# A change to a kernel

A Trainium2 kernel in raw Bass. Each change is traced through the code before it is run; then its result is given, and at the end why.

## The inputs

From the reference program:

~~~python
kernel_name = 'mk_gnn_resnorm_d2_gnn_r32_9633d2'
~~~

The reference program's inputs, by name, type and shape:

~~~text
x: float32 [3125, 16]
src: int32 [100000]
dst: int32 [100000]
L0_gnn_W1: float32 [64, 32]
L0_gnn_b1: float32 [64]
L0_gnn_W2: float32 [16, 64]
L0_gnn_b2: float32 [16]
L1_gnn_W1: float32 [16, 32]
L1_gnn_b1: float32 [32]
L1_gnn_gamma: float32 [32]
L1_gnn_beta: float32 [32]
L1_gnn_W2: float32 [32, 16]
L1_gnn_b2: float32 [16]
~~~

## The kernel

This version passes the check below. Parts that the changes do not touch are left out, as marked.

~~~python
import concourse.bass as bass
from concourse import mybir
from contextlib import ExitStack
import math
F32 = mybir.dt.float32
BF16 = mybir.dt.bfloat16
F16 = mybir.dt.float16
I32 = mybir.dt.int32
ALU = mybir.AluOpType
ACT = mybir.ActivationFunctionType
AX = mybir.AxisListType
SP = mybir.EngineType.SP
DVE = mybir.EngineType.DVE
P = 128
N_NODES = 3125
N_EDGES = 100000
D = 16
HID0 = 64
HID1 = 32
LO = 8
NB = -(-(N_NODES + 1) // LO)
NT = -(-NB // P)
TAIL = NB - (NT - 1) * P
PAD = N_NODES
QLO = 64
NQ = -(-(NB * LO) // QLO)
G = 4
NCH = -(-N_EDGES // (P * G)) * G
NG = NCH // G
RT = -(-NCH // P)
HG = 16
LN_EPS = 1e-5
WG = 32
WH = 16
NH = 2 * NG
LANES = 128
NHI = -(-NB * LO // LANES)
NKEY = NHI * WH
NA = NB * LO + WH
NBLK = 7
BLK = -(-NB * LO // NBLK)
WROW = 2 * HID0 + D
SPLIT = 3
PIECES = 8
KSRC = 6 * D
KDST = SPLIT * WG
YS = PIECES * D // 2
FROW = YS + D
NPAIR = NG // 2
SLOTS = 4
TURNS = NPAIR // SLOTS
GP = 2
FRING = 16
MAX_COUNT = 256
BASES_ARE_NODES = "a base is the smallest destination of its edges, made even, or zero: a node's number"
KR = (N_NODES - (NT - 1) * P * LO) // LO
def gnn(nc, x, src, dst, w0_in, b0_in, w0_out, b0_out, w1, b1, gamma, beta, w2, b2, consts, out):
    with ExitStack() as ctx:
        def sb(name, shape, dt=F32):
            return ctx.enter_context(nc.sbuf_tensor(name, shape, dt))
        def sem(name):
            return ctx.enter_context(nc.semaphore(name))
        cst = sb("cst", [P, 2 * P + 1 + D + SPLIT + NKEY])
        ident = cst[:, 0:P]
        same_unit = cst[:, P:2 * P]
        lane32 = cst[:, 2 * P:2 * P + 1]
        same_feat = cst[:, 2 * P + 1:2 * P + 1 + D]
        part_of = cst[:, 2 * P + 1 + D:2 * P + 1 + D + SPLIT]
        iota_k = cst[:, 2 * P + 1 + D + SPLIT:]
        iota_b = iota_k[:, 0:NB]
        ones_col = iota_k[:, 1:2]
        h_base_i = sb("h_base_i", [P, 4], I32)
# ... lines 73 to 83 left out
        iota_h = sb("iota_h", [P, NKEY], F16)
# ... lines 85 to 102 left out
        x_n = sb("x_n", [P, NT * LO, D])
# ... lines 104 to 118 left out
        def esb(name, shape, dt=F32):
            size = (2 if dt in (BF16, F16) else 4) * math.prod(shape[1:])
            words[stage] = words.get(stage, 0) + -(-size // 64) * 16
            return stage.enter_context(nc.sbuf_tensor(name, shape, dt))
# ... lines 123 to 131 left out
        node_i = esb("node_i", [P, 2, NCH], I32)
        a_f = esb("a_f", [P, 2, NCH])
        b_f = esb("b_f", [P, 2, NCH])
# ... lines 135 to 142 left out
        part_i = esb("part_i", [P, 2, NCH], I32)
        q_bf = esb("q_bf", [P, 2, NCH], BF16)
        p_bf = esb("p_bf", [P, 2, NCH], BF16)
# ... lines 146 to 148 left out
        tab = esb("tab", [P, NT, LO, 2 * D])
        w_proj = esb("w_proj", [P, LO, 2 * HID0])
        xa = esb("xa", [P, NB])
        w_f32 = esb("w_f32", [P, 2 * HID0])
        w_parts = esb("w_parts", [P, SPLIT, 2 * HID0], BF16)
        rel_rows = esb("rel_rows", [P, 2, G * P], BF16)
        f_tab = esb("f_tab", [P, NT * LO, FROW])
        x_rest = esb("x_rest", [P, NT * LO, D])
        w_table = esb("w_table", [P, SPLIT, NT * LO, WROW], BF16)
        w_proj_f = esb("w_proj_f", [P, NT * LO, 2 * HID0])
        stage.close()
        bias_rep = esb("bias_rep", [P, G * 4, D])
        idx_stage = esb("idx_stage", [P, 2, 2, G], I32)
        g_xy = esb("g_xy", [P, 2, G, 2, 2 * D])
        xT = esb("xT", [64, 2, G * P])
# ... lines 164 to 173 left out
        RING = 4
# ... lines 175 to 203 left out
        hist_d = nc.dram_tensor("hist_d", (2, NQ * QLO), F32, kind="Internal").ap()
        table = [nc.dram_tensor(f"table{k}", (NB * LO, w), F32, kind="Internal").ap()
                 for k, w in enumerate((2 * D, D, D))]
        f_table = nc.dram_tensor("f_table", (NB * LO, FROW), F32, kind="Internal").ap()
        w_rows = nc.dram_tensor("w_rows", (SPLIT, NB * LO + WG, WROW), BF16, kind="Internal").ap()
        dst_d = nc.dram_tensor("dst_d", (NCH * P,), BF16, kind="Internal").ap()
        g_base_d = nc.dram_tensor("g_base_d", (NG,), I32, kind="Internal").ap()
        h_base_d = nc.dram_tensor("h_base_d", (NH,), I32, kind="Internal").ap()
        banks = [ctx.enter_context(nc.psum_tensor(f"bank{i}", [P, 512], F32)) for i in range(8)]
# ... lines 213 to 219 left out
        nodes_in = sem("nodes_in")
        padded = sem("padded")
# ... lines 222 to 227 left out
        xp_ready = sem("xp_ready")
# ... lines 229 to 232 left out
        dve_general = sem("dve_general")
        idx_rows = sem("idx_rows")
        idx_cols = sem("idx_cols")
        parts = sem("parts")
# ... lines 237 to 245 left out
        tab_out = [sem(f"tab_out{k}") for k in range(3)]
# ... lines 247 to 290 left out
        proj_out = sem("proj_out")
# ... lines 292 to 325 left out
        n_loads = {}
        PROJ_OUT = 16 * (2 * SPLIT + 1)
        block = ctx.enter_context(nc.Block())
        @block.sync
        def _(sync):
            def load(dst_ap, src_ap, which=None):
                which = which or loaded
                n_loads[which] = n_loads.get(which, 0) + 16
                nc.sync.dma_start(dst_ap, src_ap).then_inc(which, 16)
            m = (NT - 1) * P * LO
            left = N_NODES - m - KR * LO
            sync.wait_ge(padded, 1)
            full = N_EDGES // P
            for s, e in enumerate((src, dst)):
# ... lines 340 to 390 left out
            sync.wait_ge(hist_sb, 1)
            nc.sync.dma_start(hist_d.rearrange("s (p q) -> p s q", q=QLO), hist[:, :, :]).then_inc(hist_out, 16)
            sync.wait_ge(hist_out, 16)
            for s in range(2):
# ... lines 395 to 398 left out
                nc.sync.dma_start(cnt[KR:KR + 1, s, NT - 1, 0:left],
                                  hist_d[s, m + KR * LO:N_NODES].rearrange("(b a) -> b a", b=1)).then_inc(hist_in, 16)
            def store_table(k, tile):
                sync.wait_ge(tab_ready[k], 1 if k else 2)
                nc.sync.dma_start(table[k][0:m, :].rearrange("(t b a) f -> b t (a f)", b=P, a=LO),
                                  tile[:, 0:NT - 1, :]).then_inc(tab_out[k], 16)
                nc.sync.dma_start(table[k][m:NB * LO, :].rearrange("(b a) f -> b (a f)", a=LO),
                                  tile[0:TAIL, NT - 1, :]).then_inc(tab_out[k], 16)
            sync.wait_ge(tab_ready[0], 1)
            ft = f_tab[:, :, :].rearrange("p (t a) f -> p t (a f)", a=LO)
            nc.sync.dma_start(f_table[0:m, :].rearrange("(t b a) f -> b t (a f)", b=P, a=LO), ft[:, 0:NT - 1, :]).then_inc(f_tab_out, 16)
            nc.sync.dma_start(f_table[m:NB * LO, :].rearrange("(b a) f -> b (a f)", a=LO), ft[0:TAIL, NT - 1, :]).then_inc(f_tab_out, 16)
            sync.wait_ge(proj_sb, 1)
            for k in range(SPLIT):
                wt = w_table[:, k, :, :].rearrange("p (t a) f -> p t (a f)", a=LO)
                nc.sync.dma_start(w_rows[k, 0:m, :].rearrange("(t b a) f -> b t (a f)", b=P, a=LO), wt[:, 0:NT - 1, :]).then_inc(proj_out, 16)
                nc.sync.dma_start(w_rows[k, m:NB * LO, :].rearrange("(b a) f -> b (a f)", a=LO), wt[0:TAIL, NT - 1, :]).then_inc(proj_out, 16)
            nc.sync.dma_start(w_rows[:, NB * LO:NB * LO + WG, :].rearrange("k n f -> n k f"),
                              no_rows[:, :].unsqueeze(1).to_broadcast([WG, SPLIT, WROW])).then_inc(proj_out, 16)
            store_table(0, tab[:, :, :, :].rearrange("p t a f -> p t (a f)"))
            sync.wait_ge(proj_out, PROJ_OUT)
            sync.wait_ge(rel_out, 16)
            sync.wait_ge(flag_ready, 1)
            fast = sync.value_load(flag[0:1, 0:1], min_val=0, max_val=1)
            with sync.If(fast > 0):
                def windows(i, slots):
                    n = 2 * len(slots)
                    _, bases = nc.values_load_multi_w_load_instructions(
                        g_base[0:1, bass.ds(i * (2 * SLOTS) + GP, n)], engines=(SP,), min_val=0, max_val=NB * LO - 1,
                        skip_runtime_bounds_check_because=BASES_ARE_NODES)
                    for q in range(n):
                        sync.wait_ge(f_front, i * (2 * SLOTS) + q + 1)
                        sync.nop(nofuse=True)
                        nc.sync.dma_start(f_win[0:KDST, q, :], w_rows[:, bass.ds(bases[q], WG), :]).then_inc(f_in[q], 16)
                        nc.sync.dma_start(f_dst[0:KDST, q, :],
                                          dst_d[bass.ds(i * (2 * SLOTS * G * P) + q * G * P, G * P)].unsqueeze(0)
                                          .to_broadcast([KDST, G * P])).then_inc(f_in[q], 16)
                with sync.Fori(0, TURNS) as i:
                    windows(i, range(SLOTS))
                windows(TURNS, range(NPAIR - TURNS * SLOTS))
            for k in (1, 2):
                store_table(k, y_n[:, :, :].rearrange("p (t a) f -> p t (a f)", a=LO))
                with sync.If(fast > 0):
                    sync.wait_ge(tab_out[k], 32)
                    nc.sync.dma_start(y_hl[:, 0:NHI - 1, :],
                                      table[k][0:(NHI - 1) * LANES, :].rearrange("(h l) f -> l h f", l=LANES)).then_inc(hl_in[k - 1], 16)
                    nc.sync.dma_start(y_hl[0:NB * LO - (NHI - 1) * LANES, NHI - 1, :],
# ... lines 446 to 454 left out
            sync.wait_ge(stored, 48)
        @block.gpsimd
        def _(pool):
            for tile in (x_n, w_proj, cnt, w_hid, w_ref, w1_diag, w2_diag):
                ins = nc.gpsimd.memset(tile[tuple(slice(None) for _ in tile.shape)], 0.0)
            ins.then_inc(padded_pool, 1)
            part_t = w_table[:, :, :, 0:2 * HID0]
            pool.wait_ge(win_w, 2 * NT)
            for t in range(NT):
                w = min(P, NB - t * P)
                k = slice(t * LO, (t + 1) * LO)
                nc.gpsimd.tensor_tensor(w_proj_f[0:w, k, :], w_proj_f[0:w, k, :], part_t[0:w, 0, k, :], ALU.subtract).then_inc(pool_step, 1)
                pool.wait_ge(pool_step, 3 * t + 1)
                nc.gpsimd.tensor_copy(part_t[0:w, 1, k, :], w_proj_f[0:w, k, :]).then_inc(pool_step, 1)
                pool.wait_ge(pool_step, 3 * t + 2)
                nc.gpsimd.tensor_tensor(part_t[0:w, 2, k, :], w_proj_f[0:w, k, :], part_t[0:w, 1, k, :], ALU.subtract).then_inc(pool_step, 1)
            pool.wait_ge(pool_step, 3 * NT)
            nc.gpsimd.memset(no_rows[:, :], 0.0).then_inc(parts_ready, 1)
            pool.wait_ge(parts, 1)
            pool.wait_ge(f_tab_out, 32)
            pool.wait_ge(tab_out[0], 32)
            pool.wait_ge(flag_ready, 1)
            fast = pool.value_load(flag[0:1, 0:1], min_val=0, max_val=1)
            with pool.If(fast > 0):
                for _ in range(SLOTS):
                    pool.sem_inc(f_free, 1)
                def gather(i, m):
                    j = i * SLOTS + m
                    pool.wait_ge(f_free, j + 1)
                    nc.gpsimd.tensor_copy(f_stage[:, m, :], node_i[:, 0, bass.ds(j * (2 * G), 2 * G)]).then_inc(f_staged, 1)
                    pool.wait_ge(f_staged, j + 1)
                    pool.nop(nofuse=True)
                    for c in range(2 * G):
                        nc.gpsimd.indirect_dma_start(
                            out=f_rows[:, m, c, 0:FROW], out_offset=None, in_=f_table,
                            in_offset=bass.IndirectOffsetOnAxis(ap=f_stage[:, m, c:c + 1], axis=0)
                        ).then_inc(f_gath[m], 16)
# ... lines 492 to 497 left out
                pool.wait_ge(dst_added, 1)
                nc.gpsimd.memset(counts_f[:, shares[0][0]:shares[0][1]], 0.0).then_inc(zeroed, 1)
                for _ in range(8):
                    pool.sem_inc(c_lo, 1)
                with pool.Fori(0, NH // 8) as i:
                    pool.wait_ge(c_lo, i * 8 + 8)
                    pool.nop(nofuse=True)
                    nc.gpsimd.tensor_copy(lo_stage[:, :], lo_f[:, bass.ds(i * 16, 16)]).then_inc(c_los, 1)
                    pool.wait_ge(c_los, i + 1)
                    pool.nop(nofuse=True)
                    for r in range(8):
                        pool.wait_ge(c_ps, i * 8 + r + 1)
                        pool.nop(nofuse=True)
                        nc.gpsimd.tensor_scalar(oh_lo[:, r, 0, :], iota_k[:, 0:LANES], lo_stage[:, 2 * r:2 * r + 1], None,
                                                ALU.is_equal).then_inc(c_lo, 1)
            with pool.Else():
                for u in range(2):
                    pool.sem_inc(g_free_dve, 1)
                with pool.Fori(0, NG // 2) as i:
                    for u in range(2):
                        pool.wait_ge(turned, 2 * i + u + 1)
                        nc.gpsimd.tensor_copy(idx_stage[:, u, :, :],
                                              node_i[:, :, bass.ds(i * (2 * G) + u * G, G)]).then_inc(staged, 1)
                        pool.wait_ge(staged, 2 * i + u + 1)
                        pool.nop(nofuse=True)
# ... lines 523 to 530 left out
                for k in range(2):
                    pool.wait_ge(tab_out[k + 1], 32)
                    for u in range(2):
                        pool.sem_inc(l_free[k], 1)
                    with pool.Fori(0, NG // 2) as i:
                        for u in range(2):
                            pool.wait_ge(l_free[k], 2 * i + u + 1)
                            nc.gpsimd.tensor_copy(idx_stage[:, u, 0, :],
                                                  node_i[:, 0, bass.ds(i * (2 * G) + u * G, G)]).then_inc(l_staged[k], 1)
                            pool.wait_ge(l_staged[k], 2 * i + u + 1)
                            pool.nop(nofuse=True)
# ... lines 542 to 547 left out
        def _(act):
            def front(n, u):
                act.wait_ge(turned, 2 * n + u + 1)
                nc.scalar.activation(xT[:, u, :], p_tr[u][0:64, :], ACT.Copy).then_inc(x_ready, 1)
                act.wait_ge(pre_ready, 2 * n + u - 1)
                nc.scalar.activation(hidT[:, u, :], p_hid[u][:, :], ACT.Relu,
                                     bias=bias_hid[:, 0:1]).then_inc(hid_ready, 1)
# ... lines 555 to 564 left out
            act.wait_ge(deg_ready, 1)
            nc.scalar.activation(dinv[:, :, :], dinv[:, :, :], ACT.Sqrt).then_inc(deg_root, 1)
            act.wait_ge(loaded, n_loads[loaded])
            act.wait_ge(flag_ready, 1)
            act.wait_ge(proj_out, PROJ_OUT)
            act.wait_ge(f_tab_out, 32)
            act.wait_ge(tab_out[0], 32)
            fast = act.value_load(flag[0:1, 0:1], min_val=0, max_val=1)
            def clear_counts(k):
                a, b = shares[k]
                nc.scalar.activation(counts_f[:, a:b], zeros[:, 0:1].to_broadcast([P, b - a]), ACT.Copy).then_inc(zeroed, 1)
            def rows_out(i, m):
                j = i * SLOTS + m
                for gg in range(2):
                    act.wait_ge(f_turned, j * 2 + gg + 1)
                    turned_b = p_tr[gg][:, 0:G * P // 2].bitcast(BF16)
                    nc.scalar.activation(f_xT[0:KSRC, gg, :], turned_b[0:KSRC, :], ACT.Copy)
                    nc.scalar.activation(f_ohT[KSRC:P, 2 * (m % SLOTS) + gg, :], turned_b[KSRC:P, :], ACT.Copy).then_inc(f_xready, 1)
# ... lines 583 to 601 left out
                for m in range(NPAIR - TURNS * SLOTS):
                    fast_front(TURNS, m, TURNS * SLOTS + m + 1 < NPAIR)
                act.wait_ge(acc_ready[3], 1)
                act.wait_ge(dst_added, 1)
                clear_counts(1)
            with act.Else():
                with act.Fori(0, NG // 2) as i:
                    front(i + 1, 0)
                    front(i + 1, 1)
            def root(k):
                act.wait_ge(root_in[k], 1)
                nc.scalar.activation(st[:, 2, :], st[:, 2, :], ACT.Sqrt).then_inc(root_out[k], 1)
            def build_counts():
                clear_counts(2)
                def counts_out(i):
                    for r in range(8):
                        act.wait_ge(c_ps, i * 8 + r + 9)
                        act.nop(nofuse=True)
                        act.wait_ge(c_added, i * 8 + r + 1)
                        nc.scalar.activation(cnt_stage[:, r % 4, :], banks[r][:, 0:NKEY], ACT.Copy).then_inc(c_sb, 1)
                with act.Fori(0, NH // 8) as i:
                    counts_out(i)
            def product(k):
                with act.If(fast > 0):
                    if k == 0:
                        build_counts()
                    for blk in range(1, NBLK, 2):
                        act.wait_ge(sp_ps[k], blk + 1)
                        nc.scalar.activation(agg3[:, blk * BLK:(blk + 1) * BLK], banks[blk][0:3 * D, 0:BLK],
                                             ACT.Copy).then_inc(sp_act[k], 1)
# ... lines 632 to 642 left out
        def _(vec):
            counted = {dve: 0, dve_fast: 0, dve_general: 0}
            def step(ins, at=None, on=dve):
                counted[on] += 1
                ins.then_inc(on, 1)
                vec.wait_ge(on, counted[on] if at is None else at[0] * at[1] + counted[on])
            def tick(ins, on):
                counted[on] += 1
                ins.then_inc(on, 1)
            def settle(on, at=None):
                vec.wait_ge(on, counted[on] if at is None else at[0] * at[1] + counted[on])
            V = nc.vector
            def cover(tiles):
                for tile, value in tiles:
                    ins = V.memset(tile[tuple(slice(None) for _ in tile.shape)], value)
                return ins
            cover(((rows_i, PAD), (dst_rows, PAD))).then_inc(padded, 1)
            cover(((zeros, 0.0), (ones3, 1.0), (g_base, 0), (f_win, 0.0), (viol, 0.0), (tab, 0.0), (f_tab, 0.0),
                   (s_n, 0.0))).then_inc(padded, 1)
            vec.wait_ge(padded, 2)
            vec.wait_ge(idx_in, n_loads[idx_in])
            V.tensor_copy(rows_f[:, :, :, :], rows_i[:, :, :, :]).then_inc(idx_rows, 1)
            step(V.tensor_copy(iota_q[:, :, :], iota_b[:, 0:QLO].unsqueeze(2).to_broadcast([P, QLO, HG])))
# ... lines 666 to 682 left out
            V.tensor_tensor(rel_rows[0:halves, :, :], dr, g_base_f[0:halves, :].unsqueeze(2).to_broadcast([halves, 2, G * P]),
                            ALU.subtract).then_inc(rel_ready, 1)
            vec.wait_ge(idx_cols, 1)
            for s in range(2):
                for t in range(2):
                    w = min(4 * P, NCH - t * 4 * P)
                    ins = V.tensor_copy(node_i[:, s, t * 4 * P:t * 4 * P + w], banks[1 + 2 * s + t][:, 0:w])
            ins.then_inc(q_ready, 1)
            vec.wait_ge(q_ready, 1)
            def part_of_node(mask, shift, to):
                if shift is None:
                    step(V.tensor_scalar(part_i[:, :, :], node_i[:, :, :], mask, None, ALU.bitwise_and))
                else:
                    step(V.tensor_scalar(part_i[:, :, :], node_i[:, :, :], shift, None, ALU.logical_shift_right))
                step(V.tensor_copy(to[:, :, :], part_i[:, :, :]))
            part_of_node(QLO - 1, None, q_bf)
            part_of_node(None, 6, p_bf)
            vec.wait_ge(nodes_in, n_loads[nodes_in])
            pieces = f_tab[:, :, 0:YS].bitcast(BF16)
            step(V.tensor_copy(pieces[:, :, 0:D], x_n[:, :, :]))
            step(V.tensor_tensor(x_rest[:, :, :], x_n[:, :, :], pieces[:, :, 0:D], ALU.subtract))
            step(V.tensor_copy(pieces[:, :, D:2 * D], x_rest[:, :, :]))
            step(V.tensor_tensor(pieces[:, :, 2 * D:3 * D], x_rest[:, :, :], pieces[:, :, D:2 * D], ALU.subtract))
            V.tensor_copy(pieces[:, :, 3 * D:6 * D], pieces[:, :, 0:3 * D])
            V.tensor_copy(pieces[:, :, 6 * D:8 * D], pieces[:, :, 0:2 * D])
            step(V.tensor_copy(w_parts[:, 0, :], w_f32[:, :]))
            step(V.tensor_tensor(w_f32[:, :], w_f32[:, :], w_parts[:, 0, :], ALU.subtract))
            step(V.tensor_copy(w_parts[:, 1, :], w_f32[:, :]))
            step(V.tensor_tensor(w_parts[:, 2, :], w_f32[:, :], w_parts[:, 1, :], ALU.subtract))
            step(V.tensor_scalar(w_all[:, :], w_parts[:, 0, :], part_of[:, 0:1], None, ALU.mult))
            for r in (1, 2):
                step(V.scalar_tensor_tensor(w_all[:, :], w_parts[:, r, :], part_of[:, r:r + 1], w_all[:, :], ALU.mult, ALU.add))
            step(V.tensor_copy(f_win[KDST:P, :, 0:2 * HID0], w_all[KDST:P, :].unsqueeze(1).to_broadcast([P - KDST, 2 * SLOTS, 2 * HID0])))
            with vec.Fori(0, NCH // HG) as i:
                for s in range(2):
                    vec.wait_ge(hist_used[s], i + 1)
                    V.tensor_tensor(oh_q[:, s, :, :], q_bf[:, s, bass.ds(i * HG, HG)].unsqueeze(1).to_broadcast([P, QLO, HG]),
                                    iota_q[:, :, :], ALU.is_equal)
                    V.tensor_tensor(oh_p[:, s, :, :], p_bf[:, s, bass.ds(i * HG, HG)].unsqueeze(1).to_broadcast([P, NQ, HG]),
                                    iota_q[:, 0:NQ, :], ALU.is_equal).then_inc(oh_hist[s], 1)
            vec.wait_ge(hist_done, 1)
            V.tensor_copy(hist[:, :, :], misc[0:NQ, 0:2 * QLO].rearrange("p (s q) -> p s q", s=2)).then_inc(hist_sb, 1)
            part_of_node(LO - 1, None, a_f)
            part_of_node(None, 3, b_f)
            step(V.tensor_scalar(part_i[:, 0, :], node_i[:, 0, :], LANES - 1, None, ALU.bitwise_and))
            step(V.tensor_copy(lo_f[:, :], part_i[:, 0, :]))
            step(V.tensor_scalar(part_i[:, 0, :], node_i[:, 0, :], 7, None, ALU.logical_shift_right))
            vec.wait_ge(base_in, 32)
            step(V.tensor_tensor(dst_rel[:, :].rearrange("p (h c) -> p h c", c=2),
                                 node_i[:, 1, :].rearrange("p (h c) -> p h c", c=2),
                                 h_base[:, :].unsqueeze(2).to_broadcast([P, NH, 2]), ALU.subtract))
            step(V.scalar_tensor_tensor(key_f[:, :], part_i[:, 0, :], float(WH), dst_rel[:, :], ALU.mult, ALU.add))
            V.tensor_tensor(dst_rel[:, :].rearrange("p (g c) -> p g c", c=G),
                            node_i[:, 1, :].rearrange("p (g c) -> p g c", c=G),
                            g_base[:, GP:].unsqueeze(2).to_broadcast([P, NG, G]), ALU.subtract)
            V.tensor_copy(iota_h[:, :], iota_k).then_inc(parts, 1)
            vec.wait_ge(hist_in, 96)
            c2 = cnt[:, :, :, :].rearrange("p s t a -> p s (t a)")
            step(V.tensor_reduce(viol[:, 6:7], c2[:, 1, :], AX.X, ALU.max))
            step(V.tensor_scalar(viol[:, 6:7], viol[:, 6:7], MAX_COUNT + 0.5, None, ALU.is_ge))
            V.tensor_reduce(viol[:, 7:8], viol[:, 0:7], AX.X, ALU.add).then_inc(viol_ready, 1)
            step(V.tensor_tensor(dinv[:, 0, :], c2[:, 0, :], c2[:, 1, :], ALU.add))
            V.tensor_scalar(dinv[:, 0, :], dinv[:, 0, :], 1e-5, None, ALU.max)
            V.tensor_scalar(dinv[:, 1, :], c2[:, 1, :], 1.0, None, ALU.add).then_inc(deg_ready, 1)
            vec.wait_ge(deg_root, 1)
# ... lines 748 to 750 left out
            y_f = f_tab[:, :, YS:FROW]
            V.tensor_tensor(y_f, x_n[:, :, :], d0, ALU.mult).then_inc(tab_ready[0], 1)
            vec.wait_ge(tab_ready[0], 1)
            part_y = w_table[:, :, :, 2 * HID0:]
# ... lines 755 to 757 left out
            vec.wait_ge(parts_ready, 1)
            V.tensor_tensor(part_y[:, 2, :, :], x_rest[:, :, :], part_y[:, 1, :, :], ALU.subtract).then_inc(proj_sb, 1)
            tabv = tab[:, :, :, :].rearrange("p t a f -> p (t a) f")
            V.tensor_copy(tabv[:, :, 0:D], x_n[:, :, :])
# ... lines 762 to 764 left out
            vec.wait_ge(flag_ready, 1)
            vec.wait_ge(loaded, n_loads[loaded])
            step(V.tensor_copy(b3_b[:, 0, :], b3_f[:, :]))
            step(V.tensor_tensor(b3_r[:, :], b3_f[:, :], b3_b[:, 0, :], ALU.subtract))
# ... lines 769 to 771 left out
            for r in (1, 2):
                step(V.scalar_tensor_tensor(b3_b[:, 0, :], b3_b[:, r, :], ident[0:3, r:r + 1], b3_b[:, 0, :], ALU.mult, ALU.add))
            V.tensor_copy(bias3[:, :].rearrange("p (c f) -> p c f", f=D),
                          b3_b[:, 0, :].unsqueeze(1).to_broadcast([3, 4 * G, D])).then_inc(w_ready, 1)
            vec.wait_ge(proj_out, PROJ_OUT)
            vec.wait_ge(f_tab_out, 32)
            vec.wait_ge(tab_out[0], 32)
            fast = vec.value_load(flag[0:1, 0:1], min_val=0, max_val=1)
            def bcast(t):
                return t.unsqueeze(2).to_broadcast([P, G * 2, D])
            def reflect(n, u, at):
                vec.wait_ge(ref_ready, 2 * n + u - 1)
                ins = V.tensor_tensor(v[:, :, :], p_ref[u][:, 0:G * 2 * D].rearrange("p (c f) -> p c f", f=D),
# ... lines 785 to 816 left out
            def one_hots(n, r0, sides, chunk, ready, used):
                for c in range(G):
                    for s in sides:
                        r = r0 % RING
                        vec.wait_ge(used, n + r0)
                        V.tensor_scalar(oh_b[:, r, :], iota_b, b_f[:, s, bass.ds(chunk + c, 1)], None,
                                        ALU.is_equal).then_inc(ready, 1)
                        r0 += 1
                return r0
            def fb(t):
                return t.unsqueeze(2).to_broadcast([P, 4 * G, D])
            def dst_one_hots(i, m, gg):
                q, turn = 2 * (m % SLOTS) + gg, i + m // SLOTS
                vec.wait_ge(f_in[q], turn * 32 + 32)
                V.tensor_scalar(f_ohT[0:KDST, q, :], f_dst[0:KDST, q, :], lane32[0:KDST, :], None, ALU.is_equal).then_inc(f_ohdt, 1)
            def add_window(j, w, gg, base):
                vec.wait_ge(f_wadd, j * 2 + gg + 1)
                k = 2 * (1 - w) + gg
                V.tensor_tensor(acc_dst[:, bass.ds(base, WG)], acc_dst[:, bass.ds(base, WG)],
                                misc[0:D, k * WG:(k + 1) * WG], ALU.add).then_inc(f_wadd, 1)
            def src_one_hot(j, m, c):
                vec.wait_ge(f_ohu, j * (2 * G) + c + 1)
                V.tensor_scalar(f_ohb[:, (m * 2 * G + c) % FRING, :], iota_b, b_f[:, 0, bass.ds(j * (2 * G) + c, 1)], None,
                                ALU.is_equal).then_inc(f_oh, 1)
            def fast_pair(i, m, ahead, bases, at):
# ... lines 842 to 871 left out
                V.tensor_tensor(f_z[:, :, 1, :], f_rows[:, m, :, YS:YS + D], prod2[:, :, 0, :], ALU.subtract)
                V.tensor_tensor(f_z[:, :, 0, :], f_rows[:, m, :, YS + D:YS + 2 * D], prod2[:, :, 1, :], ALU.subtract).then_inc(f_free, 1)
                src_one_hot(j, m, 4)
                vec.wait_ge(f_free, j + SLOTS + 1)
# ... lines 876 to 898 left out
            def add_bases(i, n):
                _, bases = nc.values_load_multi_w_load_instructions(
                    g_base[0:1, bass.ds(i * (2 * SLOTS), n)], engines=(DVE,), min_val=0, max_val=NB * LO - 1,
                    skip_runtime_bounds_check_because=BASES_ARE_NODES)
                return bases
            def half_one_hots(i, r):
                h = i * 8 + r
                vec.wait_ge(c_ps, h + 5)
                for c in range(2):
                    V.tensor_scalar(oh_key[:, r % 4, c, :], iota_h[:, :], key_f[:, bass.ds(h * 2 + c, 1)], None,
                                    ALU.is_equal)
                V.tensor_scalar(oh_lo[:, r % 8, 1, :], iota_h[:, 0:LANES], lo_f[:, bass.ds(h * 2 + 1, 1)], None,
                                ALU.is_equal).then_inc(c_key, 1)
            def half_bases(i):
                _, bases = nc.values_load_multi_w_load_instructions(
                    h_base[0:1, bass.ds(i * 8, 8)], engines=(DVE,), min_val=0, max_val=NB * LO - 1,
                    skip_runtime_bounds_check_because=BASES_ARE_NODES)
                return bases
            def half_add(i, r, base):
                h = i * 8 + r
                vec.wait_ge(c_sb, h + 9)
                vec.wait_ge(c_added, h + 4)
                V.tensor_tensor(counts[:, :, bass.ds(base, WH)], counts[:, :, bass.ds(base, WH)],
                                cnt_stage[:, r % 4, :].rearrange("p (h d) -> p h d", d=WH), ALU.add).then_inc(c_added, 1)
            def nodes_from(bank, on):
                w = (NT - 1) * LO
                V.tensor_copy(s_n[:, 0:w, :], bank[:, 0:w * D].rearrange("p (c f) -> p c f", f=D))
                step(V.tensor_copy(s_n[0:TAIL, w:w + LO, :],
                                   bank[0:TAIL, w * D:(w + LO) * D].rearrange("p (c f) -> p c f", f=D)), on=on)
            def to_nodes(k):
                vec.wait_ge(acc_ready[k], 1)
                V.tensor_copy(al[:, :], acc[:, 0:NB]).then_inc(al_ready[k], 1)
                vec.wait_ge(nl_ready[k], 1)
                nodes_from(misc, dve_general)
            FSP = 9
            SPG = 13
# ... lines 935 to 964 left out
                V.tensor_tensor(s_n[:, 0:w, :], s_n[:, 0:w, :], p_ref[0][:, 0:w * D].rearrange("p (c f) -> p c f", f=D), ALU.add)
                V.tensor_tensor(s_n[0:TAIL, w:w + LO, :], s_n[0:TAIL, w:w + LO, :],
                                p_ref[0][0:TAIL, w * D:(w + LO) * D].rearrange("p (c f) -> p c f", f=D),
                                ALU.add).then_inc(dst_added, 1)
                vec.wait_ge(dst_added, 1)
            with vec.Else():
                step(V.tensor_copy(bias_rep[:, :, :].rearrange("p (g s) f -> p g (s f)", s=2),
                                   bias_ref[:, :, :].rearrange("p s f -> p (s f)").unsqueeze(1).to_broadcast([P, 2 * G, 2 * D])), on=dve_general)
                before = counted[dve_general]
                with vec.Fori(0, NG // 2) as i:
                    for u in range(2):
                        chunk = i * (2 * G) + u * G
                        reflect(i + 1, u, (i, 2 * SPG, chunk))
# ... lines 978 to 981 left out
            def nbc(t):
                return t.unsqueeze(2).to_broadcast([P, NT * LO, D])
            def layer_norm(k, to, last=None):
                step(V.tensor_reduce(st[:, 0, :], s_n[:, :, :], AX.X, ALU.add))
                step(V.tensor_scalar(st[:, 1, :], st[:, 0, :], 1.0 / D, None, ALU.mult))
# ... lines 987 to 1037 left out
            def product(k):
# ... lines 1039 to 1041 left out
                step(V.tensor_copy(y3[:, :, 1, :], r_hl[:, :, :]), on=dve_fast)
                V.tensor_tensor(y3[:, :, 2, :], r_hl[:, :, :], y3[:, :, 1, :], ALU.subtract).then_inc(y3_ready[k], 1)
                if k == 0:
                    build_counts()
# ... lines 1046 to 1050 left out
            def sum_over_edges(k):
                with vec.If(fast > 0):
                    product(k)
                with vec.Else():
                    aggregate(k)
                    to_nodes(k + 1)
# ... lines 1057 to 1065 left out
            def zero_padding(t):
                for a in range(N_NODES - (NB - 1) * LO, LO):
                    r = (a - 4) * HID1
                    ins = V.memset(t[r:r + HID1, 1, NB - 1:NB], 0.0)
                step(ins)
# ... lines 1071 to 1101 left out
        def _(pe):
            M = nc.tensor.matmul
# ... lines 1104 to 1109 left out
            ins.then_inc(idx_cols, 1)
            pe.wait_ge(nodes_in, n_loads[nodes_in])
            for t in range(NT):
                w = min(P, NB - t * P)
# ... lines 1114 to 1139 left out
            def turn(i, m):
                slot, time = m % SLOTS, i + m // SLOTS
                pe.wait_ge(f_gath[slot], time * (16 * 2 * G) + 16 * 2 * G)
                pe.nop(nofuse=True)
                for gg in range(2):
                    out_b = p_tr[gg][:, 0:G * P // 2].bitcast(BF16)
                    for c in range(G):
                        ins = nc.tensor.transpose(out_b[:, c * P:(c + 1) * P],
                                                  f_rows[:, slot, gg * G + c, 0:YS].bitcast(BF16), ident_b[:, :])
                    ins.then_inc(f_turned, 1)
# ... lines 1150 to 1167 left out
            def reflections(j, w, c):
                if c == 0:
                    M(p_ref[w][:, 0:4 * G * D], ones3[:, :], bias3[:, :], start=True, stop=False, skip_group_check=True)
                if c % G == 0:
                    pe.wait_ge(f_relu, j * 2 + c // G + 1)
                ins = M(p_ref[w][:, c * 2 * D:(c + 1) * 2 * D], f_hid[:, c // G, (c % G) * P:(c % G + 1) * P], w_ref[:, :],
                        start=False, stop=(c == 2 * G - 1), skip_group_check=True)
                if c == 2 * G - 1:
                    ins.then_inc(f_ref, 1)
            def scatter_windows(j, w):
                pe.wait_ge(f_mready, j + 1)
                for gg in range(2):
                    k = 2 * w + gg
                    for c in range(gg * G, gg * G + G):
                        ins = M(misc[0:D, k * WG:(k + 1) * WG], f_msg[:, w, 2 * c + 1, :], f_ohd[:, w, c, :],
                                start=(c % G == 0), stop=(c % G == G - 1))
                ins.then_inc(f_winps, 1)
            def scatter_chunk(j, m, c):
                pe.wait_ge(f_oh, j * (2 * G) + c + 1)
                M(acc[:, 0:NB], f_m8[:, m % 2, c, :, :].rearrange("p a f -> p (a f)"), f_ohb[:, (m * 2 * G + c) % FRING, :],
                  start=False, stop=False, skip_group_check=True).then_inc(f_ohu, 1)
            def count_half(i, r):
                h = i * 8 + r
                pe.wait_ge(c_sb, h + 1)
                pe.wait_ge(c_lo, h + 9)
                pe.wait_ge(c_key, h + 1)
                for c in range(2):
                    ins = M(banks[r][:, 0:NKEY], oh_lo[:, r, c, :], oh_key[:, r % 4, c, :], start=(c == 0), stop=(c == 1))
                ins.then_inc(c_ps, 1)
            def front(n, u):
                pe.wait_ge(gathered[u], n * (16 * 2 * G))
                pe.nop(nofuse=True)
                for c in range(G):
                    ins = nc.tensor.transpose(p_tr[u][0:64, c * P:(c + 1) * P],
                                              g_xy[:, u, c, :, :].rearrange("p s f -> p (s f)"), ident)
                ins.then_inc(turned, 1)
                pe.wait_ge(x_ready, 2 * n + u - 1)
                M(p_hid[u][:, :], w_hid[:, :], xT[:, u, :], start=True, stop=True).then_inc(pre_ready, 1)
                pe.wait_ge(v_taken, 2 * n + u - 1)
                pe.wait_ge(hid_ready, 2 * n + u - 1)
                for c in range(G):
                    ins = M(p_ref[u][:, c * 2 * D:(c + 1) * 2 * D], hidT[:, u, c * P:(c + 1) * P], w_ref[:, :],
                            start=True, stop=True)
                ins.then_inc(ref_ready, 1)
            def scatter(n, u, i):
                pe.wait_ge(m_ready, 2 * n + u - 1)
                for c in range(2 * G):
                    k = u * 2 * G + c
                    r = k % RING
                    pe.wait_ge(oh_ready, i * (2 * 2 * G) + k + 1)
                    ins = M(acc[:, 0:NB], m8[:, u, c, :, :].rearrange("p a f -> p (a f)"), oh_b[:, r, :],
                            start=False, stop=False, skip_group_check=True)
                    ins.then_inc(oh_used, 1)
            def clear():
                return M(acc[:, 0:NB], zeros[:, :], iota_b, start=True, stop=False, skip_group_check=True)
            def close(k):
                M(acc[:, 0:NB], zeros[:, :], iota_b, start=False, stop=True, skip_group_check=True).then_inc(acc_ready[k], 1)
            def to_tiles(bank, src_t, done):
                for t in range(NT):
                    w = min(P, NB - t * P)
                    ins = nc.tensor.transpose(bank[0:w, t * P:(t + 1) * P], src_t[:, t * P:t * P + w], ident)
                ins.then_inc(done, 1)
# ... lines 1230 to 1244 left out
                def front_and_scatter(i, m, ahead=True):
                    j = i * SLOTS + m
                    fast_front(i, m, ahead)
                    scatter_windows(j - 2, m % 2)
                    for c in range(2 * G):
                        scatter_chunk(j - 2, m - 2, c)
                        reflections(j, m % 2, c)
# ... lines 1252 to 1307 left out
            def build_counts():
                for _ in range(8):
                    pe.sem_inc(c_ps, 1)
                    pe.sem_inc(c_sb, 1)
                with pe.Fori(0, NH // 8) as i:
                    for r in range(8):
                        count_half(i, r)
# ... lines 1315 to 1333 left out
            def sum_over_edges(k):
                with pe.If(fast > 0):
                    product(k)
                with pe.Else():
                    aggregate(k)
                    pe.wait_ge(al_ready[k + 1], 1)
                    to_tiles(misc, al, nl_ready[k + 1])
# ... lines 1341 to 1361 left out
def kernel(**inputs):
# ... lines 1363 to 1365 left out
    from concourse.bass_utils import run_bass_kernel_spmd as _run
    nc = _bacc.Bacc("TRN2", target_bir_lowering=False, num_devices=1)
    lane = _np.arange(P)
    shape_consts = _np.concatenate([
        _np.eye(P), lane[:, None] % HID1 == lane[None, :] % HID1, lane[:, None] % 32,
        lane[:, None] % D == _np.arange(D)[None, :],
        lane[:, None] // (SPLIT * D) == _np.arange(SPLIT)[None, :], _np.tile(_np.arange(NKEY), (P, 1)),
    ], axis=1, dtype=_np.float32)
    given = {
        "x": inputs["x"], "src": inputs["src"], "dst": inputs["dst"],
        "w0_in": _np.asarray(inputs["L0_gnn_W1"]).T, "b0_in": inputs["L0_gnn_b1"],
        "w0_out": _np.asarray(inputs["L0_gnn_W2"]).T, "b0_out": inputs["L0_gnn_b2"],
        "w1": inputs["L1_gnn_W1"], "b1": inputs["L1_gnn_b1"], "gamma": inputs["L1_gnn_gamma"],
        "beta": inputs["L1_gnn_beta"], "w2": inputs["L1_gnn_W2"], "b2": inputs["L1_gnn_b2"],
# ... lines 1380 to 1382 left out
    for name, a in given.items():
        a = _np.ascontiguousarray(a)
        arrays[f"in_{name}"] = a
        args.append(nc.dram_tensor(f"in_{name}", a.shape, _mybir.dt.from_np(a.dtype), kind="ExternalInput").ap())
    args.append(nc.dram_tensor("out_0", (N_NODES, D), F32, kind="ExternalOutput").ap())
# ... lines 1388 to 1391 left out
~~~

## The check

Each version is built for the chip and then run in the instruction-level simulator with its race detector on. The run must end, and the outputs must be finite and agree with the reference within bounds. A version can fail by a data race, a semaphore race, a deadlock, NaN or inf, wrong values, a read of memory that it has not written, or a refusal by the build. The simulator fills memory that was never written with NaN and refuses most reads of bytes that still belong to an earlier tile. The race detector takes semaphore waits and drains, with what follows from them, as order. Queue order serves between TensorE's matmuls and transposes, except in the row-tile case below; on another engine it does not order a compute instruction's write after an earlier compute instruction's read, whatever the distance. It also counts as data races, when nothing orders them, two engines on one PSUM bank and 32-partition quadrant, reads included; two matmuls from different row tiles of one tiling mode into one bank and quadrant; and two Pool instructions in which different Q7 cores both read or both write the same 16 partitions, the cores being counted from each operand's start partition. A wait on an engine's compute instruction covers its earlier compute instructions. Most reads of SBUF or PSUM bytes last written under another tensor's name are refused, padding included.

## Change 1, to the kernel above

~~~diff
--- before.py
+++ after.py
@@ -31,11 +31,12 @@
 HG = 16
 LN_EPS = 1e-5
 WG = 32
-WH = 16
+WH = 14
 NH = 2 * NG
 LANES = 128
 NHI = -(-NB * LO // LANES)
 NKEY = NHI * WH
+NIOTA = max(NB, NKEY)
 NA = NB * LO + WH
 NBLK = 7
 BLK = -(-NB * LO // NBLK)
@@ -60,7 +61,7 @@
             return ctx.enter_context(nc.sbuf_tensor(name, shape, dt))
         def sem(name):
             return ctx.enter_context(nc.semaphore(name))
-        cst = sb("cst", [P, 2 * P + 1 + D + SPLIT + NKEY])
+        cst = sb("cst", [P, 2 * P + 1 + D + SPLIT + NIOTA])
         ident = cst[:, 0:P]
         same_unit = cst[:, P:2 * P]
         lane32 = cst[:, 2 * P:2 * P + 1]
@@ -154,6 +155,7 @@
         rel_rows = esb("rel_rows", [P, 2, G * P], BF16)
         f_tab = esb("f_tab", [P, NT * LO, FROW])
         x_rest = esb("x_rest", [P, NT * LO, D])
+        xp_rest = esb("xp_rest", [P, NT * LO, D])
         w_table = esb("w_table", [P, SPLIT, NT * LO, WROW], BF16)
         w_proj_f = esb("w_proj_f", [P, NT * LO, 2 * HID0])
         stage.close()
@@ -404,6 +406,7 @@
                                   tile[:, 0:NT - 1, :]).then_inc(tab_out[k], 16)
                 nc.sync.dma_start(table[k][m:NB * LO, :].rearrange("(b a) f -> b (a f)", a=LO),
                                   tile[0:TAIL, NT - 1, :]).then_inc(tab_out[k], 16)
+            sync.wait_ge(xp_ready, 6)
             sync.wait_ge(tab_ready[0], 1)
             ft = f_tab[:, :, :].rearrange("p (t a) f -> p t (a f)", a=LO)
             nc.sync.dma_start(f_table[0:m, :].rearrange("(t b a) f -> b t (a f)", b=P, a=LO), ft[:, 0:NT - 1, :]).then_inc(f_tab_out, 16)
@@ -415,7 +418,6 @@
                 nc.sync.dma_start(w_rows[k, m:NB * LO, :].rearrange("(b a) f -> b (a f)", a=LO), wt[0:TAIL, NT - 1, :]).then_inc(proj_out, 16)
             nc.sync.dma_start(w_rows[:, NB * LO:NB * LO + WG, :].rearrange("k n f -> n k f"),
                               no_rows[:, :].unsqueeze(1).to_broadcast([WG, SPLIT, WROW])).then_inc(proj_out, 16)
-            store_table(0, tab[:, :, :, :].rearrange("p t a f -> p t (a f)"))
             sync.wait_ge(proj_out, PROJ_OUT)
             sync.wait_ge(rel_out, 16)
             sync.wait_ge(flag_ready, 1)
@@ -436,6 +438,8 @@
                 with sync.Fori(0, TURNS) as i:
                     windows(i, range(SLOTS))
                 windows(TURNS, range(NPAIR - TURNS * SLOTS))
+            with sync.Else():
+                store_table(0, tab[:, :, :, :].rearrange("p t a f -> p t (a f)"))
             for k in (1, 2):
                 store_table(k, y_n[:, :, :].rearrange("p (t a) f -> p t (a f)", a=LO))
                 with sync.If(fast > 0):
@@ -458,6 +462,19 @@
             for tile in (x_n, w_proj, cnt, w_hid, w_ref, w1_diag, w2_diag):
                 ins = nc.gpsimd.memset(tile[tuple(slice(None) for _ in tile.shape)], 0.0)
             ins.then_inc(padded_pool, 1)
+            pool.wait_ge(nodes_in, n_loads[nodes_in])
+            pool.wait_ge(padded, 2)
+            pieces = f_tab[:, :, 0:YS].bitcast(BF16)
+            nc.gpsimd.tensor_copy(pieces[:, :, 0:D], x_n[:, :, :]).then_inc(xp_ready, 1)
+            pool.wait_ge(xp_ready, 1)
+            nc.gpsimd.tensor_tensor(xp_rest[:, :, :], x_n[:, :, :], pieces[:, :, 0:D], ALU.subtract).then_inc(xp_ready, 1)
+            pool.wait_ge(xp_ready, 2)
+            nc.gpsimd.tensor_copy(pieces[:, :, D:2 * D], xp_rest[:, :, :]).then_inc(xp_ready, 1)
+            pool.wait_ge(xp_ready, 3)
+            nc.gpsimd.tensor_tensor(pieces[:, :, 2 * D:3 * D], xp_rest[:, :, :], pieces[:, :, D:2 * D], ALU.subtract).then_inc(xp_ready, 1)
+            pool.wait_ge(xp_ready, 4)
+            nc.gpsimd.tensor_copy(pieces[:, :, 3 * D:6 * D], pieces[:, :, 0:3 * D]).then_inc(xp_ready, 1)
+            nc.gpsimd.tensor_copy(pieces[:, :, 6 * D:8 * D], pieces[:, :, 0:2 * D]).then_inc(xp_ready, 1)
             part_t = w_table[:, :, :, 0:2 * HID0]
             pool.wait_ge(win_w, 2 * NT)
             for t in range(NT):
@@ -472,7 +489,6 @@
             nc.gpsimd.memset(no_rows[:, :], 0.0).then_inc(parts_ready, 1)
             pool.wait_ge(parts, 1)
             pool.wait_ge(f_tab_out, 32)
-            pool.wait_ge(tab_out[0], 32)
             pool.wait_ge(flag_ready, 1)
             fast = pool.value_load(flag[0:1, 0:1], min_val=0, max_val=1)
             with pool.If(fast > 0):
@@ -511,6 +527,8 @@
                         nc.gpsimd.tensor_scalar(oh_lo[:, r, 0, :], iota_k[:, 0:LANES], lo_stage[:, 2 * r:2 * r + 1], None,
                                                 ALU.is_equal).then_inc(c_lo, 1)
             with pool.Else():
+                pool.wait_ge(proj_out, PROJ_OUT)
+                pool.wait_ge(tab_out[0], 32)
                 for u in range(2):
                     pool.sem_inc(g_free_dve, 1)
                 with pool.Fori(0, NG // 2) as i:
@@ -568,7 +586,6 @@
             act.wait_ge(flag_ready, 1)
             act.wait_ge(proj_out, PROJ_OUT)
             act.wait_ge(f_tab_out, 32)
-            act.wait_ge(tab_out[0], 32)
             fast = act.value_load(flag[0:1, 0:1], min_val=0, max_val=1)
             def clear_counts(k):
                 a, b = shares[k]
@@ -605,6 +622,7 @@
                 act.wait_ge(dst_added, 1)
                 clear_counts(1)
             with act.Else():
+                act.wait_ge(tab_out[0], 32)
                 with act.Fori(0, NG // 2) as i:
                     front(i + 1, 0)
                     front(i + 1, 1)
@@ -689,22 +707,17 @@
                     ins = V.tensor_copy(node_i[:, s, t * 4 * P:t * 4 * P + w], banks[1 + 2 * s + t][:, 0:w])
             ins.then_inc(q_ready, 1)
             vec.wait_ge(q_ready, 1)
-            def part_of_node(mask, shift, to):
+            def part_of_node(side, mask, shift, to, on=dve):
+                some = part_i[:, side, :]
                 if shift is None:
-                    step(V.tensor_scalar(part_i[:, :, :], node_i[:, :, :], mask, None, ALU.bitwise_and))
+                    step(V.tensor_scalar(some, node_i[:, side, :], mask, None, ALU.bitwise_and), on=on)
                 else:
-                    step(V.tensor_scalar(part_i[:, :, :], node_i[:, :, :], shift, None, ALU.logical_shift_right))
-                step(V.tensor_copy(to[:, :, :], part_i[:, :, :]))
-            part_of_node(QLO - 1, None, q_bf)
-            part_of_node(None, 6, p_bf)
+                    step(V.tensor_scalar(some, node_i[:, side, :], shift, None, ALU.logical_shift_right), on=on)
+                step(V.tensor_copy(to[:, side, :], some), on=on)
+            both = slice(0, 2)
+            part_of_node(both, QLO - 1, None, q_bf)
+            part_of_node(both, None, 6, p_bf)
             vec.wait_ge(nodes_in, n_loads[nodes_in])
-            pieces = f_tab[:, :, 0:YS].bitcast(BF16)
-            step(V.tensor_copy(pieces[:, :, 0:D], x_n[:, :, :]))
-            step(V.tensor_tensor(x_rest[:, :, :], x_n[:, :, :], pieces[:, :, 0:D], ALU.subtract))
-            step(V.tensor_copy(pieces[:, :, D:2 * D], x_rest[:, :, :]))
-            step(V.tensor_tensor(pieces[:, :, 2 * D:3 * D], x_rest[:, :, :], pieces[:, :, D:2 * D], ALU.subtract))
-            V.tensor_copy(pieces[:, :, 3 * D:6 * D], pieces[:, :, 0:3 * D])
-            V.tensor_copy(pieces[:, :, 6 * D:8 * D], pieces[:, :, 0:2 * D])
             step(V.tensor_copy(w_parts[:, 0, :], w_f32[:, :]))
             step(V.tensor_tensor(w_f32[:, :], w_f32[:, :], w_parts[:, 0, :], ALU.subtract))
             step(V.tensor_copy(w_parts[:, 1, :], w_f32[:, :]))
@@ -722,8 +735,8 @@
                                     iota_q[:, 0:NQ, :], ALU.is_equal).then_inc(oh_hist[s], 1)
             vec.wait_ge(hist_done, 1)
             V.tensor_copy(hist[:, :, :], misc[0:NQ, 0:2 * QLO].rearrange("p (s q) -> p s q", s=2)).then_inc(hist_sb, 1)
-            part_of_node(LO - 1, None, a_f)
-            part_of_node(None, 3, b_f)
+            part_of_node(0, LO - 1, None, a_f)
+            part_of_node(0, None, 3, b_f)
             step(V.tensor_scalar(part_i[:, 0, :], node_i[:, 0, :], LANES - 1, None, ALU.bitwise_and))
             step(V.tensor_copy(lo_f[:, :], part_i[:, 0, :]))
             step(V.tensor_scalar(part_i[:, 0, :], node_i[:, 0, :], 7, None, ALU.logical_shift_right))
@@ -735,7 +748,7 @@
             V.tensor_tensor(dst_rel[:, :].rearrange("p (g c) -> p g c", c=G),
                             node_i[:, 1, :].rearrange("p (g c) -> p g c", c=G),
                             g_base[:, GP:].unsqueeze(2).to_broadcast([P, NG, G]), ALU.subtract)
-            V.tensor_copy(iota_h[:, :], iota_k).then_inc(parts, 1)
+            V.tensor_copy(iota_h[:, :], iota_k[:, 0:NKEY]).then_inc(parts, 1)
             vec.wait_ge(hist_in, 96)
             c2 = cnt[:, :, :, :].rearrange("p s t a -> p s (t a)")
             step(V.tensor_reduce(viol[:, 6:7], c2[:, 1, :], AX.X, ALU.max))
@@ -775,7 +788,6 @@
                           b3_b[:, 0, :].unsqueeze(1).to_broadcast([3, 4 * G, D])).then_inc(w_ready, 1)
             vec.wait_ge(proj_out, PROJ_OUT)
             vec.wait_ge(f_tab_out, 32)
-            vec.wait_ge(tab_out[0], 32)
             fast = vec.value_load(flag[0:1, 0:1], min_val=0, max_val=1)
             def bcast(t):
                 return t.unsqueeze(2).to_broadcast([P, G * 2, D])
@@ -968,6 +980,9 @@
                                 ALU.add).then_inc(dst_added, 1)
                 vec.wait_ge(dst_added, 1)
             with vec.Else():
+                part_of_node(1, LO - 1, None, a_f, dve_general)
+                part_of_node(1, None, 3, b_f, dve_general)
+                vec.wait_ge(tab_out[0], 32)
                 step(V.tensor_copy(bias_rep[:, :, :].rearrange("p (g s) f -> p g (s f)", s=2),
                                    bias_ref[:, :, :].rearrange("p s f -> p (s f)").unsqueeze(1).to_broadcast([P, 2 * G, 2 * D])), on=dve_general)
                 before = counted[dve_general]
@@ -1369,7 +1384,7 @@
     shape_consts = _np.concatenate([
         _np.eye(P), lane[:, None] % HID1 == lane[None, :] % HID1, lane[:, None] % 32,
         lane[:, None] % D == _np.arange(D)[None, :],
-        lane[:, None] // (SPLIT * D) == _np.arange(SPLIT)[None, :], _np.tile(_np.arange(NKEY), (P, 1)),
+        lane[:, None] // (SPLIT * D) == _np.arange(SPLIT)[None, :], _np.tile(_np.arange(NIOTA), (P, 1)),
     ], axis=1, dtype=_np.float32)
     given = {
         "x": inputs["x"], "src": inputs["src"], "dst": inputs["dst"],
~~~

### Trace

1. The diff, in order.
 - Constants: `WH` 16 to 14, new `NIOTA`; `cst` and the host table follow it.
 - New stage tile `xp_rest`, placed before `w_table` and `w_proj_f`.
 - Sync: adds `sync.wait_ge(xp_ready, 6)`; `store_table(0, ...)` moves into a new `sync.Else()`.
 - Pool: six instructions now write `pieces` in `f_tab`, through `xp_rest`, counted by `xp_ready`. The wait on `tab_out[0]` moves into Else, with a `proj_out` wait added.
 - ACT: the `tab_out[0]` wait moves into Else.
 - DVE: the six `pieces` instructions are removed. `part_of_node` takes a side; side 1 of `a_f`/`b_f` is built only in Else, on `dve_general`. The `iota_h` source is sliced, and the `tab_out[0]` wait moves into Else.

2. Sizes under `WH = 14`. NB = ceil(3126/8) = 391, NT = 4, TAIL = 7, NCH = 784, NG = 196, NH = 392. NHI = ceil(3128/128) = 25. NKEY falls from 400 to 350, so `iota_k[:, 0:NB]` would be out of range without NIOTA = max(391, 350) = 391. The host tile is `_np.arange(NIOTA)` and the `cst` width ends in `NIOTA`, so they agree. `iota_h` is `[P, 350]`, and its copy is now `iota_k[:, 0:NKEY]`, also 350. `iota_k[:, 0:LANES]` needs 128. These shapes close.

3. The count windows. `count_half` writes `banks[r][:, 0:NKEY]`, 350 fp32 = 1400 bytes, inside a 2 KiB bank. `rearrange("p (h d) -> p h d", d=WH)` splits 350 into 25 x 14. NA = 3128 + 14 = 3142; the highest even base, 3124, plus 14 gives 3138, inside. The last product block ends at 7 * 447 = 3129, inside NA. With two-byte counts a row is 6284 bytes, a whole number of words, so a view as F32 remains possible. The declarations of `counts` and `shares` are left out.

4. Could 14 destinations be too few for a half of 256 edges? The mean degree is 100000/3125 = 32, so a half of sorted destinations spans about 9 nodes, plus one for the even base. If a half spans more, the violation flag (its lines left out) would select the general path rather than give wrong counts. `key_f` uses `float(WH)`, so its stride follows. No fault in the printed lines.

5. New Pool chain, first reads. `x_n` is memset by Pool, then loaded; `pool.wait_ge(nodes_in, n_loads[nodes_in])` comes first. The sync body is traced before the Pool body, so the dictionary entry exists. `f_tab` is memset by DVE in the second `cover`, whose increment brings `padded` to 2, and Pool waits for 2. `pieces` is 64 fp32 words = 128 bf16, all under `f_tab`'s own name. The six instructions write 0:16, `xp_rest`, 16:32, 32:48, 48:96 and 96:128: every piece is covered. `xp_rest` is written whole before its first read.

6. Order inside the chain. The waits run 1, 2, 3, 4, each before the instruction that reads the earlier result. The copy to 48:96 reads 0:48, and its wait for 4 covers the third piece. The copy to 96:128 reads 0:32, also covered. The last two write disjoint bytes. The Trainium skill says consecutive Pool instructions are no barrier between Q7 cores; here every operand starts at partition 0 with 128 partitions, so each core keeps its own 16. Mixed fp32/bf16 copies and subtracts are forms Pool already uses on `part_t`.

7. Is `xp_ready` counted elsewhere? It was declared before the change, and no printed line other than the new ones uses it. On those lines six increments meet `sync.wait_ge(xp_ready, 6)` exactly. Any use in unprinted lines cannot be judged.

8. Does Pool now hang? It waits for `nodes_in` and `padded` after issuing the `padded_pool` increment. DVE reaches `padded` 2 with no printed wait on Pool before it. Sync issues the node loads before its new wait. No cycle shows.

9. Reader of `f_tab`. Sync holds the `f_table` DMAs until `xp_ready` 6 and `tab_ready[0]` 1; the latter covers `y_f`. Pool writes words 0:64 of each row and DVE words 64:80, so the two engines do not meet. Everyone who later waits for `f_tab_out` 32 inherits Pool's completed use of `xp_rest`, which closes reuse of its bytes after `stage.close()`.

10. Who writes `x_rest` now? The removed DVE line did. Its printed reader is `V.tensor_tensor(part_y[:, 2, :, :], x_rest[:, :, :], part_y[:, 1, :, :], ALU.subtract)`. That reader computes y's third piece, so `x_rest` must by then hold y's remainder, not x's; the writer falls in lines 755 to 757, left out. The old x remainder would have given wrong y pieces in the passing kernel, so no dependence on the removed write follows.

11. Fast path without `tab_out[0]`. No DMA reads `tab` there any more, but DVE still writes it. Can later tiles on those bytes be written before that? Sync, Pool and ACT all wait for `flag_ready`. Three lines are left out between the first `tabv` copy and DVE's own `flag_ready` wait; the tab's second half and its increment belong there. The flag's writer is not printed. If DVE writes it after `tab`, the wait covers `tab`. ACT also waits for all of `proj_out`. This is a possible exposure, not a shown one.

12. Pool on the fast path never waits for `proj_out`. The old `tab_out[0]` wait was for DMAs that sync issued after those of `proj_out`. `w_table` moves up within its stage by 32*16*4 = 2048 bytes, however. Could it now reach a tile that Pool's gathers fill, such as `f_rows`? Those declarations are left out, so the overlap cannot be formed. This stays a risk.

13. Waits with the moved store. Sync, Pool, ACT and DVE all keep `tab_out[0]` only in Else, where sync issues the two DMAs, reaching 32. No printed PE line waits on it; PE's front uses `gathered` and `f_gath`. The final stores use k = 1 and 2. No fast-path hang in the printed code.

14. `part_of_node`. With `both` the shapes are `[P, 2, 784]`, as before; with 0 they are `[P, 784]` on both sides. Each step waits. The printed fast use is `b_f[:, 0, ...]`; `fast_pair` is partly left out. Side 1 is built in Else before `one_hots` on the same engine, and `before = counted[dve_general]` is taken after those four steps, so the loop counts shift together. Whether `part_i` shares bytes with general-path tiles is not printed; it matters only when the flag is 0.

15. Space: `xp_rest` adds 2048 bytes to a stage, while `cst`, `iota_h` and the key tiles shrink. The total cannot be formed.

16. Weighing. Sizes, Pool order, counts and branch waits close. The riskiest new access is Pool's write of `pieces` and `xp_rest`, closed by `pool.wait_ge(padded, 2)` before and `sync.wait_ge(xp_ready, 6)` after. What remains is a race through the shifted stage bytes or the missing fast-path wait, supported by no printed line. The forecast is a pass.

Verdict before the run: it passes the check (chance of passing: 75 in 100).

### Result

The version passed the check.

## Why change 1 passed

A near version deadlocked:

~~~text
DeadlockException: Deadlock detected!
simulate(): machine quiescent with 18 timeline(s) still parked — deadlock:
  core 0 I-1143: parked on SemWait { wait: SyncWait { sync_type: semaphore, id: 177, ant_name: Some("root_in0"), wait_mode: sem_ge_imm, wait_value: Some(1), wait_reg: None }, receive_overhead_ns: 8 }
  core 0 I-2556: parked on SemWait { wait: SyncWait { sync_type: semaphore, id: 113, ant_name: Some("dve_step"), wait_mode: sem_ge_imm, wait_value: Some(49), wait_reg: None }, receive_overhead_ns: 7 }
[cut]
~~~

From that version to this one:

~~~diff
--- before.py
+++ after.py
@@ -708,11 +708,11 @@
             ins.then_inc(q_ready, 1)
             vec.wait_ge(q_ready, 1)
-            def part_of_node(side, mask, shift, to):
+            def part_of_node(side, mask, shift, to, on=dve):
                 some = part_i[:, side, :]
                 if shift is None:
-                    step(V.tensor_scalar(some, node_i[:, side, :], mask, None, ALU.bitwise_and))
+                    step(V.tensor_scalar(some, node_i[:, side, :], mask, None, ALU.bitwise_and), on=on)
                 else:
-                    step(V.tensor_scalar(some, node_i[:, side, :], shift, None, ALU.logical_shift_right))
-                step(V.tensor_copy(to[:, side, :], some))
+                    step(V.tensor_scalar(some, node_i[:, side, :], shift, None, ALU.logical_shift_right), on=on)
+                step(V.tensor_copy(to[:, side, :], some), on=on)
             both = slice(0, 2)
             part_of_node(both, QLO - 1, None, q_bf)
@@ -981,6 +981,6 @@
                 vec.wait_ge(dst_added, 1)
             with vec.Else():
-                part_of_node(1, LO - 1, None, a_f)
-                part_of_node(1, None, 3, b_f)
+                part_of_node(1, LO - 1, None, a_f, dve_general)
+                part_of_node(1, None, 3, b_f, dve_general)
                 vec.wait_ge(tab_out[0], 32)
                 step(V.tensor_copy(bias_rep[:, :, :].rearrange("p (g s) f -> p g (s f)", s=2),
~~~

The easiest place to break was the count behind `step`. It does `counted[on] += 1` while the program is written, whichever branch is being written, but `ins.then_inc(on, 1)` adds only if that branch runs. So a step written inside `vec.Else()` must not use a counter that is still waited on after the branch by code that also follows the other arm, unless that arm makes up the increments. This rule comes from the code.

The new Else calls make four steps: two calls, each with two `step`s. Here they pass `dve_general`, so these four leave `dve` untouched. The printed uses of `dve_general` lie on the general path, and `before = counted[dve_general]` is read after the four.

In the near version the same calls fell to the default `dve`. When the fast branch runs, four increments never come, yet later waits include them. The message fits: one instruction is parked on `dve_step`, by its name the `dve` counter, at 49. It is likely the wait of a step after the branch; without the missing four, the count would stand at 45. Likely ACT's `act.wait_ge(root_in[k], 1)` is the wait on `root_in0`, starved because DVE stands still. The message names the semaphores, not the cause. Had the general branch run, the four increments would have come, so the deadlock and its repair point to the fast branch.

On a chip. No chip run of this version is shown, and a pass in the simulator leaves that open.

The trace in hindsight. The forecast was right. The nearest deciding step is 14: "taken after those four steps, so the loop counts shift together" is true, but it checks only the general loop. It never asks what the Else steps would do to `dve` waits after the branch, which is where the near version stopped; step 13 looked for fast-path hangs only through `tab_out[0]`. Steps 10, 11 and 12 rested on left-out lines (`x_rest`'s writer, the flag's writer, the shifted stage bytes), as did the flag guess in step 4. The pass settles steps 10, 11 and 12 for the branch that ran, in the simulator. It does not show that the flag would catch a half that spans too many nodes, so that guess in step 4 stays open; step 14's doubt about `part_i` on the general path stays open too.

To carry over. When work moves into one arm of a runtime branch and its waits use a count kept while the program is written, check that the counter is not waited on after the branch by code that also follows the other arm.
